# Text and graph embedding, long convolution and top-two expert layer

A Trainium2 kernel in raw Bass, and a series of changes to it. Each change is traced through the code, then its result is given.

The kernel works through 64 sequences of 128 tokens in 16 steps of four, with buffers alternating on `p`. Pool gathers embedding rows; PE transposes and projects them and forms the graph features, while ACT empties PSUM and DVE does the layer norms into `Hs`. During the same steps SP loads each of eight experts' weights into `wst`; ACT and DVE split them into high and low bf16 parts in `blob`, and the parts are stored to DRAM. A long convolution through `toep` follows, then two experts are chosen for each token, and 71 tiles of 256 rows pass through the expert layers and are scatter-added to the output. The engines are ordered by explicit counting semaphores and DVE drains.

## The inputs

The reference program's inputs, by name, type and shape:

~~~text
x: int32 [64, 128]
fside_BSS_adj_cooc: float32 [64, 128, 128]
itok_BS_1_30519: int32 [64, 128]
fside_BSS_adj_het: float32 [64, 128, 128]
itok_BS_0_30521: int32 [64, 128]
fside_BSS_adj_isg: float32 [64, 128, 128]
itok_BS_1_30520: int32 [64, 128]
L0_tok_word_emb: float32 [30522, 192]
L0_tok_pos_emb: float32 [128, 192]
L0_tok_W_cooc: float32 [16, 192]
L0_tok_b_cooc: float32 [16]
L0_tok_W_het: float32 [16, 192]
L0_tok_b_het: float32 [16]
L0_tok_W_isg: float32 [16, 192]
L0_tok_b_isg: float32 [16]
L0_tok_W_proj: float32 [192, 240]
L0_tok_b_proj: float32 [192]
L0_tok_ln_gamma: float32 [192]
L0_tok_ln_beta: float32 [192]
L0_attn_w1: float32 [16, 3]
L0_attn_b1: float32 [16]
L0_attn_w2: float32 [16, 16]
L0_attn_b2: float32 [16]
L0_attn_w3: float32 [192, 16]
L0_attn_b3: float32 [192]
L0_attn_freq: float32 [16]
L0_attn_deltas_abs: float32 [192]
L0_attn_bias: float32 [192]
L0_ffn_Wr: float32 [8, 192]
L0_ffn_Wi: float32 [8, 768, 192]
L0_ffn_bi: float32 [8, 768]
L0_ffn_Wo: float32 [8, 192, 768]
L0_ffn_bo: float32 [8, 192]
~~~

## The kernel

This version passes the check below. Parts that the changes do not touch are left out, as marked.

~~~python
from contextlib import ExitStack
import concourse.bass as bass
from concourse import mybir
B, S, D = 64, 128, 192
V = 30522
GRAPHS, GD = 3, 16
E, F = 8, 768
D0 = 128
D1 = D - D0
PG = D1 + GRAPHS * GD
Q = 4
NQ = B // Q
FC = F // 128
WI, WO = 2 * F, FC * D
WE = WI + WO
UP, DOWN = WI + FC, WO + D
BLOB = UP + DOWN
XROW = 2 * D + 4
TS = 256
NT = (2 * B * S + E * (TS - 1)) // TS
NC = NT * TS // 128
CC = 8
NCH = D // CC
RING = 4
KG = GRAPHS * Q
QG = 4
GRP = QG * Q
NG = NQ // QG
XR = D // D1
HC = D // 2
PIECES = ((0, 8), (8, 24), (32, 32))
GROUPS = ((0, 32), (32, 32))
HALF = B // 2
W3 = 3
WB = 2
ROUNDS = -(-NT // WB)
FIRST = 3
AHEAD = 5
RX = 6
RY = 4
TG = 16
TB = B // TG
PICKS = 2 * TB
ID_0 = float((127 + 7 - B) * S)
NFFT = 2 * S
EPS_TOK, EPS_LN = 1e-12, 1e-5
TWO_PI = 6.283185307179586
C1 = 6.28125
C2 = 0.0019350051879882812
C3 = TWO_PI - C1 - C2
MAGIC = 12582912.0
SPARE = 2 * TS
LATE = 8
def tower(nc, t, out):
    fp32, bf16, i32, u32 = mybir.dt.float32, mybir.dt.bfloat16, mybir.dt.int32, mybir.dt.uint32
    ALU, ACT, AX = mybir.AluOpType, mybir.ActivationFunctionType, mybir.AxisListType
    ctx = ExitStack()
    with ctx:
        def sb(name, shape, dt=fp32):
            return ctx.enter_context(nc.sbuf_tensor(name, shape, dt))
        def sem(name):
            return ctx.enter_context(nc.semaphore(name))
        def repeat(ap, at, n):
            dims = [list(d) for d in ap.ap]
            dims.insert(at, [0, n])
            return bass.AP(tensor=ap.tensor, offset=ap.offset, ap=dims)
        def reverse(ap):
            dims = [list(d) for d in ap.ap]
            step, n = dims[-1]
            dims[-1] = [-step, n]
            return bass.AP(tensor=ap.tensor, offset=ap.offset + step * (n - 1), ap=dims)
        def after(eng, semaphore, value):
            if not isinstance(value, int) or value > 0:
                eng.wait_ge(semaphore, value)
        def steps(eng, n, body, first=1, last=0):
            for it in range(first):
                body(it)
            with eng.Fori(first, n - last) as it:
                body(it)
            for it in range(n - last, n):
                body(it)
        out_rows = out[0:B * S, :].rearrange("(b s) d -> b s d", s=S)
        kpad_d = nc.dram_tensor("kpad_d", (D, NFFT), fp32).ap()
        xtab_d = nc.dram_tensor("xtab_d", (B * S, XROW // 2), fp32).ap()
        blob_d = nc.dram_tensor("blob_d", (E, 128, BLOB), fp32).ap()
        def parts(room):
            up_w, down_w = room[:, 0:UP], room[:, UP:BLOB]
            return (up_w[:, 0:WI // 2].bitcast(bf16), up_w[:, WI // 2:WI].bitcast(bf16), up_w[:, WI:UP],
                    down_w[:, 0:WO // 2].bitcast(bf16), down_w[:, WO // 2:WO].bitcast(bf16), down_w[:, WO:DOWN])
        ident = sb("ident", [128, 128])
        identb = sb("identb", [128, 128], bf16)
        tri = sb("tri", [128, 128], bf16)
        ones_b = sb("ones_b", [128, 128], bf16)
        zero_f = sb("zero_f", [128, 2, D])
        iota_f = sb("iota_f", [128, 256])
        iota_r = sb("iota_r", [128, NC, 2], bf16)
        cst = sb("cst", [128, 128 + 128 + 256 + 128 + 1 + NC + 2 * TG])
        powers = cst[:, 641 + NC:641 + NC + 2 * TG].rearrange("p (k g) -> p k g", k=2)
        mean_w = sb("mean_w", [128, Q])
        cs = sb("cs", [128, 2, KG])
        ids_i = sb("ids_i", [128, 1 + GRAPHS, B], i32)
        wp0 = sb("wp0", [128, D])
        wp1 = sb("wp1", [PG, D])
        posb = sb("posb", [128, D])
        scale_shift = sb("scale_shift", [128, 2 * D])
        gamma, beta = scale_shift[:, 0:D], scale_shift[:, D:2 * D]
        wg = sb("wg", [128, 2, GRAPHS, 128])
        gbias = sb("gbias", [128, 1])
        wr = sb("wr", [128, XR, 128])
        onesf = sb("onesf", [128, E])
        junk = sb("junk", [128, 1])
        filt = sb("filt", [128, 2, 4])
        net = sb("net", [16, 16 + D + 3 + 16 + S])
        w2T, w3T, net_cols = net[:, 0:16], net[:, 16:16 + D], net[:, 16 + D:19 + D]
        w1T, net_z = net[0:3, 19 + D:35 + D], net[0:3, 35 + D:35 + D + S]
        kT = sb("kT", [128, 2, NFFT])
        emb_g = sb("emb_g", [128, 2, Q, D])
        ev_g = sb("ev_g", [128, 2, GRAPHS, Q, D])
        adj_s = sb("adj_s", [128, 2, GRAPHS, Q, 128])
        gt_s = sb("gt_s", [128, 2, KG])
        xt0 = sb("xt0", [128, 2, Q * 128])
        xt1 = sb("xt1", [128, 2, Q * 128])
        ys = sb("ys", [128, 2, Q, D])
        stats = sb("stats", [128, GRP, 6])
        mv = sb("mv", [128, GRP, 2])
        rs = sb("rs", [128, 3, HALF])
        ln1 = sb("ln1", [128, Q])
        ln2 = sb("ln2", [128, 2, 2, Q])
        ln3 = sb("ln3", [128, 2, B])
        Hs = sb("Hs", [128, B, D])
# ... lines 131 to 137 left out
        U = U_room[:, 0:D * B]
# ... lines 139 to 155 left out
        def carve(n):
            at[0] += n
            assert at[0] <= 2 * GRAPHS * Q * D
            return rt[:, at[0] - n:at[0]]
# ... lines 160 to 163 left out
        def of_group(room, g):
            first, n = GROUPS[g]
            return room[:, E * first:E * (first + n)].rearrange("p (e b) -> p e b", e=E)
# ... lines 167 to 186 left out
        def sums(i):
            return bank[5 + i // 2][:, (i % 2) * NC:(i % 2 + 1) * NC]
# ... lines 189 to 191 left out
        def carve_h(n):
            at_h[0] += n
            assert at_h[0] <= D * B
            return flat[:, at_h[0] - n:at_h[0]]
        hf = [carve_h(FC * TS).rearrange("p (f n) -> p f n", f=FC) for _ in range(W3)]
        hh = [carve_h(FC * TS // 2).bitcast(bf16).rearrange("p (f n) -> p f n", f=FC) for _ in range(W3)]
        hl = [carve_h(FC * TS // 2).bitcast(bf16).rearrange("p (f n) -> p f n", f=FC) for _ in range(W3)]
        yo = carve_h(RY * 2 * D).rearrange("p (a h d) -> p a h d", a=RY, h=2)
        xg_f = blob[:, 0:RX * XROW].rearrange("p (a h x) -> p a h x", a=RX, h=2)
        xs = wst[:, 0:2 * 2 * D].bitcast(bf16).rearrange("p (a h x) -> p a h x", a=2, h=2)
        xgT = wst[:, 4 * D:4 * D + W3 * 3 * TS // 2].bitcast(bf16).rearrange("p (a c n) -> p a c n", a=W3, c=3)
        wk = sb("wk", [128, W3, 2])
        bank = [ctx.enter_context(nc.psum_tensor(f"bank{i}", [128, 512], fp32)) for i in range(8)]
        loaded = sem("loaded")
        ids_in = sem("ids_in")
        cast_done = sem("cast_done")
        filt_step = sem("filt_step")
        filt_in = sem("filt_in")
        filt_arg = sem("filt_arg")
        kpad_stored = sem("kpad_stored")
        kready = sem("kready")
# ... lines 213 to 218 left out
        ev_in = [[sem(f"ev_in{p}{j}") for j in range(GRAPHS)] for p in range(2)]
        pool_turn = sem("pool_turn")
        sp_turn = sem("sp_turn")
        summed = sem("summed")
        colsum = sem("colsum")
        cs_ready = sem("cs_ready")
        emb_t = sem("emb_t")
        xt_ready = sem("xt_ready")
        gvec = sem("gvec")
        gt_ready = sem("gt_ready")
        gfeat = sem("gfeat")
        gfeat_ready = sem("gfeat_ready")
        proj = sem("proj")
        proj_read = sem("proj_read")
        ln_ready = sem("ln_ready")
        rows_done = sem("rows_done")
        moments_done = sem("moments_done")
        w_in = sem("w_in")
        w_hi = sem("w_hi")
# ... lines 238 to 284 left out
        N_LOADS = 17
        def landed_by(q):
            return 16 * (q // 2 + 1)
        def store_expert(eng, e):
            eng.wait_ge(w_lo, e + 1)
            eng.dma_start(blob_d[bass.ds(e, 1), :, :].rearrange("e p x -> p (e x)"), blob[:, :]).then_inc(w_out, 16)
        @block.sync
        def _(sp):
            n = [0]
            def load(dst, src):
                n[0] += 1
                sp.dma_start(dst, src).then_inc(loaded, 16)
            sp.dma_start(ids_i[:, :, :], t["ids"].rearrange("p (j b) -> p j b", j=1 + GRAPHS)).then_inc(ids_in, 16)
            load(cst[:, :], t["cst"])
            load(wp0[:, :], t["WpT"][0:D0, :])
# ... lines 300 to 317 left out
            assert n[0] == N_LOADS, n[0]
            def load_adj(i, p):
                for j in range(GRAPHS):
                    sp.dma_start(adj_s[:, p, j, :, :].rearrange("p r h -> p (r h)"),
                                 t["adj"][j][bass.ds(i * Q, Q), :, :].rearrange("b (c r) h -> (b c) (r h)", r=Q)).then_inc(adj_in[p], 16)
            def load_expert(e):
                sp.dma_start(wst[:, :], t["wsrc"][bass.ds(e, 1), :, :].rearrange("e p x -> p (e x)")).then_inc(w_in, 16)
                bi, bo = parts(blob)[2], parts(blob)[5]
                sp.dma_start(bi, t["bi"][bass.ds(e, 1), :, :].rearrange("e p x -> p (e x)")).then_inc(w_in, 16)
                sp.dma_start(bo,
                              t["bo"][bass.ds(e, 1), :, :].rearrange("e o x -> o (e x)").to_broadcast([128, D])).then_inc(w_in, 16)
            load_adj(0, 0)
            load_adj(1, 1)
            load_expert(0)
            with sp.Fori(0, NQ // 2 - 1) as it:
                for p in range(2):
                    sp.wait_ge(colsum, 2 * it + p + 1)
                    load_adj(2 * it + p + 2, p)
                sp.wait_ge(w_out, 16 * (it + 1))
                sp.sem_inc(sp_turn, 1)
                load_expert(it + 1)
            sp.wait_ge(kready, 2)
            sp.dma_start(kpad_d[0:D0, :], kT[:, 0, :]).then_inc(kpad_stored, 16)
            sp.dma_start(kpad_d[D0:D, :], kT[0:D1, 1, :]).then_inc(kpad_stored, 16)
            sp.wait_ge(kpad_stored, 32)
            def load_toep(c, s):
                src = bass.AP(tensor=kpad_d.tensor, offset=c * (CC * NFFT), ap=[[1, 128], [NFFT, CC], [1, 128]])
                sp.dma_start(toep[:, s, :, :], src).then_inc(toep_in[s], 16)
            sp.wait_ge(gvec, NQ)
            for s in range(RING):
                load_toep(s, s)
            store_expert(sp, E - 1)
            with sp.Fori(1, NCH // RING) as it:
                for s in range(RING):
                    sp.wait_ge(turned, it * RING + s + 1 - RING)
                    load_toep(it * RING + s, s)
            def store_rows(g):
                sp.dma_start(out_rows[bass.ds(g * GRP, GRP), :, :].rearrange("b s d -> s b d"),
                             Hs[:, bass.ds(g * GRP, GRP), :]).then_inc(h_out, 16)
            def store_inputs(g):
                sp.wait_ge(wts_done, g // 2 + 1)
                sp.sem_inc(sp_turn, 1)
                sp.wait_ge(ln_done, QG * (g + 1))
                sp.sem_inc(sp_turn, 1)
                sp.dma_start(xtab_d[bass.ds(g * (GRP * S), GRP * S), :].rearrange("(b s) x -> s b x", s=S),
                             xrow_f[:, bass.ds(g * GRP, GRP), :]).then_inc(xrow_out, 16)
# ... lines 364 to 369 left out
            for g in range(NG):
                store_inputs(g)
            sp.wait_ge(w_out, 16 * E)
            sp.wait_ge(xrow_out, 16 * NG)
            sp.wait_ge(eid_done, 1)
            def expert(q):
                return sp.value_load(eid[0:1, bass.ds(q, 1)], min_val=0, max_val=E - 1)
            def load_up(e, w):
                sp.dma_start(wbuf[w][:, 0:UP], blob_d[bass.ds(e, 1), :, 0:UP].rearrange("e p x -> p (e x)")).then_inc(wi_in[w], 16)
            def load_down(e, w):
                sp.dma_start(wbuf[w][:, UP:BLOB], blob_d[bass.ds(e, 1), :, UP:BLOB].rearrange("e p x -> p (e x)")).then_inc(wo_in[w], 16)
# ... lines 381 to 383 left out
            def reload_up(q, w):
                e, held = expert(q), expert(q - WB)
                sp.wait_ge(gelu, FC // 2 * (q - WB + 1))
                sp.sem_inc(sp_turn, 1)
                with sp.If(e != held):
                    load_up(e, w)
                with sp.Else():
                    sp.sem_inc(wi_in[w], 16)
            def reload_down(q, w):
                e, held = expert(q), expert(q - WB)
                sp.wait_ge(biased, q - WB + 1)
                sp.sem_inc(sp_turn, 1)
                with sp.If(e != held):
                    load_down(e, w)
                with sp.Else():
                    sp.sem_inc(wo_in[w], 16)
            def reload(it):
                for w in range(WB):
                    q = WB * it + w
                    if isinstance(q, int) and q >= NT:
                        break
                    reload_up(q, w)
                    if not (isinstance(q, int) and q == WB):
                        reload_down(q - 1, 1 - w)
# ... lines 408 to 417 left out
        def _(pool):
            def gathers(i):
                p = i % 2
                if i > 0:
                    pool.wait_ge(ev_in[1 - p][0], 16 * Q * ((i - 1) // 2 + 1))
                after(pool, emb_t, i - 1)
                for b in range(Q):
                    pool.indirect_dma_start(emb_g[:, p, b, :], None, t["word_emb"],
                                            bass.IndirectOffsetOnAxis(ap=ids_i[:, 0, i * Q + b:i * Q + b + 1], axis=0)).then_inc(emb_in[p], 16)
                after(pool, gvec, i - 1)
                for j in range(GRAPHS):
                    if j == 2:
                        pool.wait_ge(emb_in[p], 16 * Q * (i // 2 + 1))
                    elif i > 0:
                        pool.wait_ge(ev_in[1 - p][j + 1], 16 * Q * ((i - 1) // 2 + 1))
                    for b in range(Q):
                        pool.indirect_dma_start(ev_g[:, p, j, b, :], None, t["word_emb"],
                                                bass.IndirectOffsetOnAxis(ap=ids_i[:, 1 + j, i * Q + b:i * Q + b + 1], axis=0)).then_inc(ev_in[p][j], 16)
            pool.wait_ge(ids_in, 16)
            for i in range(NQ):
                gathers(i)
            for c in range(D0 // CC, NCH):
                k = c * CC - D0
                pool.wait_ge(conv_read, c + 1)
                nc.gpsimd.tensor_copy(rest_h[:, :, k:k + CC], Hs[:, :, c * CC:(c + 1) * CC]).then_inc(rest_done, 1)
            def fetch(q):
                after(pool, hid, q - RX + 1)
                for h in range(2):
                    pool.indirect_dma_start(xg_f[:, q % RX, h, :], None, xtab_d,
                                            bass.IndirectOffsetOnAxis(ap=id_g[:, 2 * q + h:2 * q + h + 1], axis=0)).then_inc(xg_in[q % RX], 16)
            def add_rows(q):
                before = held[q] if q in held else landed_by(q - 1)
                for h in range(2):
                    if q > 1:
                        pool.wait_ge(scat[h][q % 2], landed_by(q - 2))
                    if q > 0:
                        pool.wait_ge(scat[h][(q - 1) % 2], before)
                        pool.sem_inc(pool_turn, 1)
                pool.wait_ge(yo_ready, q + 1)
                for h in range(2):
                    pool.indirect_dma_start(out, bass.IndirectOffsetOnAxis(ap=id_s[:, 2 * q + h:2 * q + h + 1], axis=0), yo[:, q % RY, h, :], None,
                                            compute_op=ALU.add).then_inc(scat[h][q % 2], 16)
            pool.wait_ge(xrow_out, 16 * NG)
            pool.wait_ge(w_out, 16 * E)
            pool.wait_ge(ids_done, 1)
            for q in range(FIRST):
                fetch(q)
            held = {NT - LATE + k: pool.value_load(late[0:1, k:k + 1], min_val=landed_by(NT - LATE - 3), max_val=landed_by(NT - 2)) for k in range(LATE)}
            pool.wait_ge(h_out, 16 * (NG + 1))
            fetched = FIRST
            for q in range(NT):
# ... lines 469 to 476 left out
        def _(pe):
            mm = nc.tensor.matmul
            pe.wait_ge(loaded, 16 * N_LOADS)
            mm(bank[7][0:16, 0:128], w1T, net_z, start=True, stop=True).then_inc(filt_step, 1)
            nc.tensor.transpose(bank[1][:, 0:128], pos[:, 0:D0], cst[:, 0:128])
            nc.tensor.transpose(bank[1][0:D1, 128:256], pos[:, D0:D], cst[:, 0:128]).then_inc(pos_t, 1)
            pe.wait_ge(pos_ts, 1)
            mm(bank[2][:, 0:D], posT0[:, :], wp0[:, :], start=True, stop=False)
            mm(bank[2][:, 0:D], posT1[:, :], wp1[0:D1, :], start=False, stop=True).then_inc(pos_t, 1)
            pe.wait_ge(cast_done, 1)
            for r in range(XR):
# ... lines 488 to 490 left out
            def filter_layer(n):
                pe.wait_ge(filt_in, n)
                if n == 1:
                    mm(bank[7][0:16, 128:256], w2T, sinb[:, 3, :], start=True, stop=True).then_inc(filt_step, 1)
                else:
                    mm(bank[7][:, 256:384], w3T[:, 0:D0], sinb[:, 4, :], start=True, stop=True)
                    mm(bank[7][0:D1, 384:512], w3T[:, D0:D], sinb[:, 4, :], start=True, stop=True).then_inc(filt_step, 1)
                    pe.wait_ge(kready, 2)
            def column_means(i, p):
                pe.wait_ge(summed, i + 1)
                after(pe, cs_ready, i)
                for j in range(GRAPHS):
                    k = p * KG + j * Q
                    last = mm(bank[0][:, k:k + Q], adj_s[:, p, j, 0, :], mean_w[:, :], start=True, stop=True)
                last.then_inc(colsum, 1)
            def turn_embeddings(it, i, p):
                after(pe, xt_ready, i)
                pe.wait_ge(emb_in[p], 16 * Q * (it + 1))
                for b in range(Q):
                    nc.tensor.transpose(bank[1][:, b * 128:(b + 1) * 128], emb_g[:, p, b, 0:D0], ident[:, :])
                    last = nc.tensor.transpose(bank[2][0:D1, b * 128:(b + 1) * 128], emb_g[:, p, b, D0:D], ident[:, :])
                last.then_inc(emb_t, 1)
            def graph_vectors(it, i, p):
                pe.wait_ge(cs_ready, i + 1)
                after(pe, gfeat_ready, i)
                for j in range(GRAPHS):
                    pe.wait_ge(ev_in[p][j], 16 * Q * (it + 1))
                    for b in range(Q):
                        k = j * Q + b
                        mm(bank[3][:, k:k + 1], ev_g[:, p, j, b, 0:D0], cs[:, p, k:k + 1], start=True, stop=True)
                        last = mm(bank[3][:, 16 + k:17 + k], ev_g[:, p, j, b, D - 128:D], cs[:, p, k:k + 1], start=True, stop=True)
                last.then_inc(gvec, 1)
            def graph_features(i):
                pe.wait_ge(gt_ready, i + 1)
                for j in range(GRAPHS):
                    for c in range(2):
                        last = mm(bank[3][:, 256:256 + Q], wg[:, c, j, :], gt_s[:, c, j * Q:(j + 1) * Q],
                                  start=j == 0 and c == 0, stop=j == GRAPHS - 1 and c == 1)
                last.then_inc(gfeat, 1)
            def project(i, p):
                after(pe, proj_read, i - 1)
                pe.wait_ge(gfeat_ready, i + 1)
                for b in range(Q):
                    ps = bank[4 + 2 * p + b // 2][:, (b % 2) * D:(b % 2 + 1) * D]
                    mm(ps, xt0[:, p, b * 128:(b + 1) * 128], wp0[:, :], start=True, stop=False)
                    last = mm(ps, xt1[0:PG, p, b * 128:(b + 1) * 128], wp1[:, :], start=False, stop=True)
                last.then_inc(proj, 1)
            def pair(it):
                for p in range(2):
                    i = 2 * it + p
                    opening = isinstance(it, int) and it == 0
                    turn_embeddings(it, i, p)
                    if not (isinstance(i, int) and i == NQ - 1):
                        column_means(i + 1, 1 - p)
                    graph_vectors(it, i, p)
                    graph_features(i)
                    if opening and p == 1:
                        filter_layer(2)
                    project(i, p)
                    if opening and p == 0:
                        filter_layer(1)
            column_means(0, 0)
            steps(pe, NQ // 2, pair, last=1)
            pe.wait_ge(rows_done, NQ)
            def chunk(it, s):
                c = it * RING + s
                pe.wait_ge(turned, c + 1)
                for k in range(CC):
                    n = 2 if k < CC - 1 else 1
                    last = mm(bank[6 + s % 2][:, k * B:(k + n) * B], tp[:, s % 2, k, :],
                              Ut[:, bass.ds(c * CC + k, n), :].rearrange("p c b -> p (c b)"), start=True, stop=True)
                last.then_inc(conv, 1)
# ... lines 563 to 570 left out
            def turn_quad(i):
# ... lines 572 to 575 left out
                for h in range(Q // 2):
                    b = i * Q + 2 * h
                    if i == 0 and h == 0:
                        pe.wait_ge(rest_done, NCH - D0 // CC)
                    for c, part in enumerate((Hs[:, b, 0:D0], Hs[:, b + 1, 0:D0], rest_h[:, b:b + 2, :].rearrange("p b d -> p (b d)"))):
                        c += XR * h
# ... lines 582 to 628 left out
            def idle_passes(n):
                for _ in range(n):
                    mm(bank[2][:, 0:128], zero_b, identb[:, :], start=True, stop=True)
# ... lines 632 to 635 left out
            def turn_rows(q):
                pe.wait_ge(x_lo, q + 1)
                for h in range(2):
                    for c in range(3):
                        last = nc.tensor.transpose(xT_ps[:, c * TS + h * 128:c * TS + h * 128 + 128],
                                                   xs[:, q % 2, h, c * 128:(c + 1) * 128], identb[:, :])
                last.then_inc(xg_t, 1)
# ... lines 643 to 685 left out
        def _(act):
            f = nc.scalar.activation
            act.wait_ge(pos_t, 1)
            f(posT0[:, :], bank[1][:, 0:128], ACT.Copy)
            f(posT1[:, :], bank[1][0:D1, 128:256], ACT.Copy).then_inc(pos_ts, 1)
            def filter_sine(n):
                act.wait_ge(filt_arg, n + 1)
                f(sinb[:, 3 + n, :], sinb[:, 2, :], ACT.Sin).then_inc(filt_in, 1)
            def filter_decay():
                trow = cst[:, 512:640]
                f(dec[:, 0, :], trow, ACT.Exp, scale=filt[:, 0, 3:4])
                f(dec[0:D1, 1, :], trow[0:D1, :], ACT.Exp, scale=filt[0:D1, 1, 3:4]).then_inc(dec_done, 1)
            filter_sine(0)
            act.wait_ge(cast_done, 1)
            act.wait_ge(loaded, 16 * N_LOADS)
            def column_copy(i, p):
                act.wait_ge(colsum, i + 1)
                after(act, gvec, i - 1)
                f(cs[:, p, :], bank[0][:, p * KG:(p + 1) * KG], ACT.Copy).then_inc(cs_ready, 1)
            def embedding_copy(i, p):
                act.wait_ge(emb_t, i + 1)
                after(act, proj, i - 1)
                f(xt0[:, p, :], bank[1][:, :], ACT.Copy)
                f(xt1[0:D1, p, :], bank[2][0:D1, :], ACT.Copy).then_inc(xt_ready, 1)
            def graphs(i, p):
                act.wait_ge(gvec, i + 1)
                f(gt_s[:, 0, :], bank[3][:, 0:KG], ACT.Copy)
                f(gt_s[:, 1, :], bank[3][:, 16:16 + KG], ACT.Copy).then_inc(gt_ready, 1)
                act.wait_ge(gfeat, i + 1)
                f(xt1[D1:PG, p, :].rearrange("p (b s) -> p b s", b=Q), repeat(bank[3][D1:PG, 256:256 + Q], 2, 128), ACT.Relu,
                  bias=gbias[D1:PG, :]).then_inc(gfeat_ready, 1)
            def normal(i, p):
                act.wait_ge(ln_ready, i + 1)
                for b in range(Q):
                    last = f(Ut[:, :, bass.ds(i * Q + b, 1)].rearrange("p c b -> p (c b)"),
                             Hs[:, bass.ds(i * Q + b, 1), :].rearrange("p b d -> p (b d)"), ACT.Identity,
                             scale=ln2[:, p, 0, b:b + 1], bias=ln2[:, p, 1, b:b + 1])
                last.then_inc(rows_done, 1)
            def split_hi(e):
                act.wait_ge(w_in, 48 * (e + 1))
                f(parts(blob)[0], wst[:, 0:WI], ACT.Copy)
                f(parts(blob)[3], wst[:, WI:WE], ACT.Copy).then_inc(w_hi, 1)
            def pairs(it):
                for p in range(2):
                    i = 2 * it + p
                    embedding_copy(i, p)
                    if not (isinstance(i, int) and i == NQ - 1):
                        column_copy(i + 1, 1 - p)
                    graphs(i, p)
                    if isinstance(i, int) and i == 0:
                        filter_decay()
                        filter_sine(1)
                    if p:
                        split_hi(it)
                    if not (isinstance(i, int) and i == 0):
                        normal(i - 1, 1 - p)
                if not (isinstance(it, int) and it > 0):
                    store_expert(act, it)
            column_copy(0, 0)
            steps(act, NQ // 2, pairs, last=1)
            def turn(it, s):
                act.wait_ge(toep_in[s], 16 * (it + 1))
                after(act, conv, it * RING + s - 1)
                f(tp[:, s % 2, :, :], reverse(toep[:, s, :, :]), ACT.Copy).then_inc(turned, 1)
            turn(0, 0)
            turn(0, 1)
            normal(NQ - 1, 1)
            for s in range(2, RING):
                turn(0, s)
# ... lines 755 to 757 left out
            def seeds(k):
                first, n = PIECES[k]
                b = slice(first, first + n)
                act.wait_ge(var_ready, k + 1)
                f(seed[:, 1, b], seed[:, 0, b], ACT.Sqrt, scale=-2.0).then_inc(seed_ready, 1)
            def turned_for(b):
                return max(0, min(NQ, -(-((b + 1) * XROW // 2 - 72 * B) // (Q * D1))))
            def row_part(b):
                if b % Q == 0:
                    act.wait_ge(moments_done, next(k for k, (first, n) in enumerate(PIECES) if b < first + n) + 1)
                last = f(xrow_f[:, b, 0:D], Hs[:, b, :], ACT.Identity, scale=ln3[:, 0, b:b + 1], bias=ln3[:, 1, b:b + 1])
                if b % Q == Q - 1:
                    last.then_inc(ln_done, 1)
            def turned_parts(i):
                p = i % 2
                src = (bank[1], bank[2]) if p == 0 else (bank[5], bank[6])
                act.wait_ge(xn_t, i + 1)
                after(act, logits, i - 1)
                f(xnT[:, p, 0:4, :], src[0][:, :].rearrange("p (c n) -> p c n", c=4), ACT.Copy)
                f(xnT[:, p, 4:6, :], src[1][:, 0:256].rearrange("p (c n) -> p c n", c=2), ACT.Copy).then_inc(xnT_ready, 1)
            def gap_exp(h):
                act.wait_ge(gap_ready, h + 1)
                b = slice(h * HALF, (h + 1) * HALF)
                f(wsm[:, 1, b], wsm[:, 0, b], ACT.Exp).then_inc(exp_done, 1)
# ... lines 782 to 798 left out
            for g in range(TG):
                act.wait_ge(hot_q_ready, g + 1)
                after(act, pick_used, g - 1)
                for k in range(2):
# ... lines 803 to 805 left out
            def row_hi(q):
                act.wait_ge(xg_in[q % RX], 32 * (q // RX + 1))
                after(act, xg_t, q - 1)
                f(xs[:, q % 2, :, 0:D], xg_f[:, q % RX, :, 0:D], ACT.Copy).then_inc(x_hi, 1)
            row_hi(0)
            act.wait_ge(h_out, 16 * (NG + 1))
            def hidden(q, w):
                bi = parts(wbuf[q % WB])[2]
                for c in range(0, FC, 2):
                    act.wait_ge(up, FC // 2 * q + c // 2 + 1)
                    for d in (c, c + 1):
                        ps = bank[2 + c // 2][:, (d % 2) * TS:(d % 2 + 1) * TS]
# ... lines 818 to 826 left out
        def _(dve):
            v = nc.vector
            fence = dve.drain
            dve.wait_ge(loaded, 16 * N_LOADS)
            v.tensor_copy(ident[:, :], cst[:, 0:128])
            v.tensor_copy(identb[:, :], cst[:, 0:128])
            v.tensor_scalar(tri[:, :], cst[:, 128:256], -1.0, None, ALU.add)
            v.tensor_copy(iota_f[:, :], cst[:, 256:512])
            v.tensor_copy(iota_r[:, :, :], repeat(cst[:, 256:256 + NC], 2, 2))
            v.memset(ones_b[:, :], 1.0)
            v.memset(zero_f[:, :, :], 0.0)
            v.memset(mean_w[:, :], 0.0)
            for h in range(2):
                v.memset(wr[:, h, (1 - h) * E:(2 - h) * E], 0.0)
                v.memset(wr[h * D1:(h + 1) * D1, 2, (1 - h) * E:(2 - h) * E], 0.0)
            v.memset(wr[:, :, 2 * E:128], 0.0)
            v.memset(share_w, 1.0 / D)
            v.memset(onesf[:, :], 1.0)
            v.tensor_scalar(rev_e[:, :], cst[:, 256:256 + E], -1.0, float(E), ALU.mult, ALU.add)
            fence()
            for b in range(Q):
                v.memset(mean_w[b * 128 // Q:(b + 1) * 128 // Q, b:b + 1], 1.0 / 128)
            v.memset(kT[:, :, S:NFFT], 0.0)
            v.memset(wg[0:128 - D1, 1, :, :], 0.0)
            for j in range(GRAPHS):
                for c, first in ((0, 0), (1, 128 - D1)):
                    v.memset(wg[first:128, c, j, 0:D1 + j * GD], 0.0)
                    v.memset(wg[first:128, c, j, D1 + (j + 1) * GD:128], 0.0)
            v.tensor_scalar(filt[:, 0, 3:4], filt[:, 0, 0:1], -1.0, None, ALU.mult)
            v.tensor_scalar(filt[0:D1, 1, 3:4], filt[0:D1, 1, 0:1], -1.0, None, ALU.mult).then_inc(cast_done, 1)
            def filter_argument(n):
                dve.wait_ge(filt_step, n + 1)
                fence()
                v.tensor_scalar(sinb[:, 0, :], bank[7][0:16, n * 128:(n + 1) * 128], net_cols[:, n:n + 1], net_cols[:, 2:3], ALU.add, ALU.mult)
                fence()
                v.tensor_scalar(sinb[:, 1, :], sinb[:, 0, :], 1.0 / TWO_PI, MAGIC, ALU.mult, ALU.add)
                fence()
                v.tensor_scalar(sinb[:, 1, :], sinb[:, 1, :], MAGIC, None, ALU.subtract)
                src = sinb[:, 0, :]
                if n:
                    dve.wait_ge(filt_in, n)
                for c in (C1, C2, C3):
                    fence()
                    v.scalar_tensor_tensor(sinb[:, 2, :], sinb[:, 1, :], -c, src, ALU.mult, ALU.add)
                    src = sinb[:, 2, :]
                fence()
                v.tensor_scalar(sinb[:, 2, :], sinb[:, 2, :], 3.1415925, -3.1415925, ALU.min, ALU.max).then_inc(filt_arg, 1)
            def filter_taps():
                dve.wait_ge(filt_step, 3)
                dve.wait_ge(dec_done, 1)
                for c, n in ((0, D0), (1, D1)):
                    kk = kT[0:n, c, 0:S]
                    v.tensor_scalar(kk, bank[7][0:n, 256 + 128 * c:384 + 128 * c], filt[0:n, c, 1:2], 1.0 / NFFT, ALU.add, ALU.mult)
                    fence()
                    v.tensor_tensor(kk, kk, dec[0:n, c, :], ALU.mult)
                    fence()
                    v.tensor_tensor(kT[0:n, c, S - 1:S], kT[0:n, c, S - 1:S], filt[0:n, c, 2:3], ALU.add).then_inc(kready, 1)
# ... lines 884 to 908 left out
            def aggregate(n):
                fence()
                for b in range(n):
                    v.bn_aggr(mv[:, b, :], stats[:, b, :])
                fence()
            def moments(n, src):
                for b in range(n):
                    v.bn_stats(stats[:, b, :], src(b))
                aggregate(n)
            def rows(i, p):
                dve.wait_ge(proj, i + 1)
                for h in range(Q // 2):
                    last = v.tensor_tensor(ys[:, p, 2 * h:2 * h + 2, :], bank[4 + 2 * p + h][:, 0:2 * D].rearrange("p (b d) -> p b d", b=2),
                                           repeat(posb[:, :], 1, 2), ALU.add)
                last.then_inc(proj_read, 1)
                fence()
                moments(Q, lambda b: ys[:, p, b, :])
                rsqrt(Q, ln1[:, :], EPS_TOK)
                h = lambda b: Hs[:, bass.ds(i * Q + b, 1), :].rearrange("p b d -> p (b d)")
                for b in range(Q):
                    v.scalar_tensor_tensor(ys[:, p, b, :], ys[:, p, b, :], mv[:, b, 0:1], gamma[:, :], ALU.subtract, ALU.mult)
                fence()
                for b in range(Q):
                    v.scalar_tensor_tensor(h(b), ys[:, p, b, :], ln1[:, b:b + 1], beta[:, :], ALU.mult, ALU.add)
                fence()
                moments(Q, h)
                after(dve, rows_done, i - 1)
                rsqrt(Q, ln2[:, p, 0, :], EPS_LN)
                v.scalar_tensor_tensor(ln2[:, p, 1, :], mv[:, 0:Q, 0], -1.0, ln2[:, p, 0, :], ALU.mult, ALU.mult).then_inc(ln_ready, 1)
                fence()
            def split_lo(e):
                dve.wait_ge(w_hi, e + 1)
                hi_up, lo_up, _, hi_down, lo_down, _ = parts(blob)
                v.tensor_tensor(lo_up, wst[:, 0:WI], hi_up, ALU.subtract)
                v.tensor_tensor(lo_down, wst[:, WI:WE], hi_down, ALU.subtract).then_inc(w_lo, 1)
            def row_sums(i, p, turn):
                dve.wait_ge(adj_in[p], 16 * GRAPHS * turn)
                a = adj_s[:, p, :, :, :]
                v.tensor_tensor(a[:, :, 0:2, :], a[:, :, 0:2, :], a[:, :, 2:4, :], ALU.add)
                fence()
                v.tensor_tensor(a[:, :, 0, :], a[:, :, 0, :], a[:, :, 1, :], ALU.add).then_inc(summed, 1)
            row_sums(0, 0, 1)
            row_sums(1, 1, 1)
            filter_argument(0)
            def pairs(it):
                if not (isinstance(it, int) and it == NQ // 2 - 1):
                    row_sums(2 * it + 2, 0, it + 2)
                rows(2 * it, 0)
                if isinstance(it, int) and it == 0:
                    filter_argument(1)
                    filter_taps()
                if not (isinstance(it, int) and it > 0):
                    split_lo(it)
                if not (isinstance(it, int) and it == NQ // 2 - 1):
                    row_sums(2 * it + 3, 1, it + 2)
                rows(2 * it + 1, 1)
            steps(dve, NQ // 2, pairs, last=1)
            split_lo(E - 1)
            fence()
            v.memset(seg[:, :, :], 1.0)
            fence()
            v.memset(seg[:, :, 0:1], 0.0)
            def add_conv(it, s):
                c = it * RING + s
                dve.wait_ge(conv, c + 1)
                h = Hs[:, :, bass.ds(c * CC, CC)]
                v.tensor_tensor(h, h, bank[6 + s % 2][:, :].rearrange("p (c b) -> p b c", b=B), ALU.add).then_inc(conv_read, 1)
            fence()
            def block_stats(r, places):
                for b in places:
                    v.bn_stats(hstats[:, b, r, :], Hs[:, b:b + 1, r * D1:(r + 1) * D1].rearrange("p b d -> p (b d)"))
# ... lines 980 to 1046 left out
            def gaps(h):
                b = slice(h * HALF, (h + 1) * HALF)
                v.tensor_tensor(wsm[:, 0, b], wsm[:, 0, b], ln3[:, 0, b], ALU.mult).then_inc(gap_ready, 1)
# ... lines 1050 to 1099 left out
            def one_hot(out, places, g, width):
                here = places[:, g, :, :].rearrange("p k (m i) -> p (k m) i", i=2)
                return v.tensor_tensor(out, repeat(iota_r[:, 0:width, :], 1, PICKS // 2), repeat(here, 2, width), ALU.is_equal)
# ... lines 1103 to 1144 left out
            def row_lo(q):
                dve.wait_ge(x_hi, q + 1)
                rows, split = xg_f[:, q % RX, :, :], xs[:, q % 2, :, :]
                v.tensor_tensor(split[:, :, D:D + D1], rows[:, :, D0:D], split[:, :, D0:D], ALU.subtract)
                v.tensor_tensor(split[:, :, D + D1:2 * D], rows[:, :, 0:D0], split[:, :, 0:D0], ALU.subtract).then_inc(x_lo, 1)
            def transposed(q, w):
                dve.wait_ge(xg_t, q + 1)
                v.tensor_copy(xgT[:, w, :, :], bank[0][:, :].bitcast(bf16)[:, 0:3 * TS].rearrange("p (c n) -> p c n", c=3)).then_inc(xgT_ready, 1)
            def weights(q, w):
                for h in range(2):
                    v.scalar_tensor_tensor(wk[:, w, h:h + 1], xg_f[:, q % RX, h, D + 1:D + 2], row_k[:, 2 * q + h:2 * q + h + 1],
                                           xg_f[:, q % RX, h, D:D + 1], ALU.mult, ALU.add)
            def split_hidden(q, w, blocks):
                for c in blocks:
                    dve.wait_ge(gelu, FC // 2 * q + c // 2 + 1)
                    last = v.tensor_tensor(hl[w][:, c:c + 2, :], hf[w][:, c:c + 2, :], hh[w][:, c:c + 2, :], ALU.subtract)
                return last
            def bias_out(q):
                w, x = q % W3, q % RY
                for h in range(2):
                    if q >= RY:
                        dve.wait_ge(scat[h][q % 2], landed_by(q - RY))
                dve.wait_ge(down, q + 1)
                v.tensor_tensor(yo[:, x, :, :], bank[5 + w][:, 0:2 * D].rearrange("p (h d) -> p h d", h=2),
                                repeat(parts(wbuf[q % WB])[5], 1, 2), ALU.add).then_inc(biased, 1)
                fence()
                for h in range(2):
                    last = v.tensor_scalar(yo[:, x, h, :], yo[:, x, h, :], wk[:, w, h:h + 1], None, ALU.mult)
                last.then_inc(yo_ready, 1)
            row_lo(0)
            transposed(0, 0)
            dve.wait_ge(h_out, 16 * (NG + 1))
            for q in range(NT):
                weights(q, q % W3)
                if q + 1 < NT:
                    row_lo(q + 1)
                after(dve, down, q - W3 + 1)
                if q == 0:
                    transposed(1, 1)
                split_hidden(q, q % W3, (0, 2))
                if 0 < q < NT - 1:
                    transposed(q + 1, (q + 1) % W3)
                split_hidden(q, q % W3, (4,)).then_inc(hid, 1)
                if q > 0:
                    bias_out(q - 1)
            bias_out(NT - 1)
def kernel(**inputs):
# ... lines 1192 to 1195 left out
    L = "L0_tok_"
# ... lines 1197 to 1200 left out
    cst = np.concatenate([np.eye(128, dtype=np.float32), (r[:, None] < r[None, :]).astype(np.float32),
                          np.tile(np.arange(256, dtype=np.float32), (128, 1)), np.tile(t[::-1], (128, 1)), r[:, None],
# ... lines 1203 to 1229 left out
    for name, x in arrays.items():
        feeds[f"in_{name}"] = np.ascontiguousarray(x)
        handles[name] = nc.dram_tensor(f"in_{name}", x.shape, mybir.dt.from_np(x.dtype), kind="ExternalInput").ap()
    handles["adj"] = [handles[f"adj{j}"] for j in range(GRAPHS)]
    out = nc.dram_tensor("out_0", (B * S + SPARE, D), mybir.dt.float32, kind="ExternalOutput").ap()
# ... lines 1235 to 1238 left out
~~~

## The check

Each version is built for the chip and then run in the instruction-level simulator with its race detector on. The run must end, and the outputs must be finite and agree with the reference within bounds. A version can fail by a data race (a PSUM bank conflict among them), a semaphore race, a deadlock, NaN or inf, wrong values, a read of memory that it has not written, or a refusal by the build. The simulator fills memory that was never written with NaN and refuses most reads of bytes that still belong to an earlier tile.

## Change 1, to the kernel above

This one passes the check and is taken as given; some later changes start from it.

~~~diff
--- before.py
+++ after.py
@@ -701,7 +701,7 @@
             def column_copy(i, p):
                 act.wait_ge(colsum, i + 1)
                 after(act, gvec, i - 1)
-                f(cs[:, p, :], bank[0][:, p * KG:(p + 1) * KG], ACT.Copy).then_inc(cs_ready, 1)
+                f(cs[:, p, 0:KG], bank[0][:, p * KG:(p + 1) * KG], ACT.Copy).then_inc(cs_ready, 1)
             def embedding_copy(i, p):
                 act.wait_ge(emb_t, i + 1)
                 after(act, proj, i - 1)
~~~

## Change 2, on top of change 1

~~~diff
--- before.py
+++ after.py
@@ -97,7 +97,8 @@
         cst = sb("cst", [128, 128 + 128 + 256 + 128 + 1 + NC + 2 * TG])
         powers = cst[:, 641 + NC:641 + NC + 2 * TG].rearrange("p (k g) -> p k g", k=2)
         mean_w = sb("mean_w", [128, Q])
-        cs = sb("cs", [128, 2, KG])
+        cs = sb("cs", [128, 2, KG + 32])
+        pick_b = sb("pick_b", [128, Q])
         ids_i = sb("ids_i", [128, 1 + GRAPHS, B], i32)
         wp0 = sb("wp0", [128, D])
         wp1 = sb("wp1", [PG, D])
@@ -118,6 +119,7 @@
         ev_g = sb("ev_g", [128, 2, GRAPHS, Q, D])
         adj_s = sb("adj_s", [128, 2, GRAPHS, Q, 128])
         gt_s = sb("gt_s", [128, 2, KG])
+        gsum = [ev_g[:, p, 0, 0:GRAPHS, :].rearrange("p b d -> p (b d)") for p in range(2)]
         xt0 = sb("xt0", [128, 2, Q * 128])
         xt1 = sb("xt1", [128, 2, Q * 128])
         ys = sb("ys", [128, 2, Q, D])
@@ -225,6 +227,8 @@
         emb_t = sem("emb_t")
         xt_ready = sem("xt_ready")
         gvec = sem("gvec")
+        gsum_ready = sem("gsum_ready")
+        gpick = sem("gpick")
         gt_ready = sem("gt_ready")
         gfeat = sem("gfeat")
         gfeat_ready = sem("gfeat_ready")
@@ -343,7 +347,7 @@
             def load_toep(c, s):
                 src = bass.AP(tensor=kpad_d.tensor, offset=c * (CC * NFFT), ap=[[1, 128], [NFFT, CC], [1, 128]])
                 sp.dma_start(toep[:, s, :, :], src).then_inc(toep_in[s], 16)
-            sp.wait_ge(gvec, NQ)
+            sp.wait_ge(gpick, NQ)
             for s in range(RING):
                 load_toep(s, s)
             store_expert(sp, E - 1)
@@ -424,7 +428,7 @@
                 for b in range(Q):
                     pool.indirect_dma_start(emb_g[:, p, b, :], None, t["word_emb"],
                                             bass.IndirectOffsetOnAxis(ap=ids_i[:, 0, i * Q + b:i * Q + b + 1], axis=0)).then_inc(emb_in[p], 16)
-                after(pool, gvec, i - 1)
+                after(pool, gpick, i - 1)
                 for j in range(GRAPHS):
                     if j == 2:
                         pool.wait_ge(emb_in[p], 16 * Q * (i // 2 + 1))
@@ -515,11 +519,24 @@
                 after(pe, gfeat_ready, i)
                 for j in range(GRAPHS):
                     pe.wait_ge(ev_in[p][j], 16 * Q * (it + 1))
+                    if j == 2:
+                        after(pe, proj_read, i - 1)
+                    n = min(D, 512 - j * D)
                     for b in range(Q):
                         k = j * Q + b
-                        mm(bank[3][:, k:k + 1], ev_g[:, p, j, b, 0:D0], cs[:, p, k:k + 1], start=True, stop=True)
-                        last = mm(bank[3][:, 16 + k:17 + k], ev_g[:, p, j, b, D - 128:D], cs[:, p, k:k + 1], start=True, stop=True)
+                        rows = slice(32 * b, 32 * b + 32)
+                        last = mm(bank[3][rows, j * D:j * D + n], cs[:, p, k:k + 32], ev_g[:, p, j, b, 0:n], start=True, stop=True)
+                for b in range(Q):
+                    k = 2 * Q + b
+                    last = mm(bank[5 + 2 * p][32 * b:32 * b + 32, 2 * D:3 * D - n], cs[:, p, k:k + 32], ev_g[:, p, 2, b, n:D], start=True, stop=True)
                 last.then_inc(gvec, 1)
+            def graph_columns(i, p):
+                pe.wait_ge(gsum_ready, i + 1)
+                for j in range(GRAPHS):
+                    for c, first in ((0, 0), (1, D - 128)):
+                        last = mm(bank[3][:, 16 * c + j * Q:16 * c + (j + 1) * Q], gsum[p][:, j * D + first:j * D + first + 128], pick_b[:, :],
+                                  start=True, stop=True)
+                last.then_inc(gpick, 1)
             def graph_features(i):
                 pe.wait_ge(gt_ready, i + 1)
                 for j in range(GRAPHS):
@@ -543,6 +560,7 @@
                     if not (isinstance(i, int) and i == NQ - 1):
                         column_means(i + 1, 1 - p)
                     graph_vectors(it, i, p)
+                    graph_columns(i, p)
                     graph_features(i)
                     if opening and p == 1:
                         filter_layer(2)
@@ -709,6 +727,10 @@
                 f(xt1[0:D1, p, :], bank[2][0:D1, :], ACT.Copy).then_inc(xt_ready, 1)
             def graphs(i, p):
                 act.wait_ge(gvec, i + 1)
+                n = 3 * D - 512
+                f(gsum[p][:, 0:512], bank[3][:, :], ACT.Copy)
+                f(gsum[p][:, 512:3 * D], bank[5 + 2 * p][:, 2 * D:2 * D + n], ACT.Copy).then_inc(gsum_ready, 1)
+                act.wait_ge(gpick, i + 1)
                 f(gt_s[:, 0, :], bank[3][:, 0:KG], ACT.Copy)
                 f(gt_s[:, 1, :], bank[3][:, 16:16 + KG], ACT.Copy).then_inc(gt_ready, 1)
                 act.wait_ge(gfeat, i + 1)
@@ -836,6 +858,8 @@
             v.memset(ones_b[:, :], 1.0)
             v.memset(zero_f[:, :, :], 0.0)
             v.memset(mean_w[:, :], 0.0)
+            v.memset(pick_b[:, :], 0.0)
+            v.memset(cs[:, :, :], 0.0)
             for h in range(2):
                 v.memset(wr[:, h, (1 - h) * E:(2 - h) * E], 0.0)
                 v.memset(wr[h * D1:(h + 1) * D1, 2, (1 - h) * E:(2 - h) * E], 0.0)
@@ -846,6 +870,7 @@
             fence()
             for b in range(Q):
                 v.memset(mean_w[b * 128 // Q:(b + 1) * 128 // Q, b:b + 1], 1.0 / 128)
+                v.memset(pick_b[b * 128 // Q:b * 128 // Q + 1, b:b + 1], 1.0)
             v.memset(kT[:, :, S:NFFT], 0.0)
             v.memset(wg[0:128 - D1, 1, :, :], 0.0)
             for j in range(GRAPHS):
~~~

The change makes `cs` the stationary operand in `graph_vectors`, copies the sums to `gsum` over `ev_g`, and picks columns with `pick_b`. Two things are to be checked: whether the spill into `bank[5 + 2 * p]` is kept apart from every other access to that bank, `filter_argument` on `bank[7]` included, and whether `gsum` is written and read only while no gather or matmul uses those bytes.

The spill takes columns `2 * D:3 * D - n`, 384 to 447, and at `p = 1` it lands in `bank[7]`. In the first pair `filter_layer(1)` writes `bank[7][0:16, 128:256]` and raises `filt_step` to 2; DVE reads that block in `filter_argument(1)`, behind `rows(0, 0)`. PE goes on to step 1. There `column_means` needs `summed` at 3, which DVE raises before `rows(0, 0)`. `graph_vectors` needs `cs_ready` 2 and `gfeat_ready` 1, which ACT raises ahead of `filter_sine(1)`, and Pool's `ev_in`. The line meant for DVE, `after(pe, proj_read, i - 1)`, has value 0 and emits no wait.

So the `b = 0` matmul may write partitions 0-31 of `bank[7]` while DVE reads partitions 0-15. The columns differ, but the Trainium skill's page "PSUM — Partial Sum Buffer" makes two engines on one bank and quadrant a collision. ACT's copy from that bank stands behind `filter_sine(1)`, which waits for `filt_arg` at 2, so it follows DVE's read; the matmul has no such wait.

`gsum` is written after `gvec` at `i + 1`, and the gather of step `i + 2` waits for `gpick` at `i + 1`; that place holds.

Verdict: it fails with a data race.

Result: the version failed with a data race.

~~~text
PsumBankConflict: PSUM bank conflict (core 0): DVE READ(bank7) and the earlier PE WRITE(bank7) both use PSUM bank 7, partitions 0-31, and nothing orders them: the earlier instruction is PE instruction #83 and engine DVE is only synchronized with PE instructions through #59. Two engines may not access one 2048-byte PSUM bank within the same 32-partition quadrant at the same time, reads included and whether or not their bytes overlap (here partitions 0-31 on PE and 0-15 on DVE): the bank is one single-ported RAM per partition and the hardware does not arbitrate. On trn2 the NEFF runs to completion and NRT reports TRAINIUM_NC_ERROR_TYPE_PSUM_COLLISION (NRT_EXEC_COMPLETED_WITH_ERR, code 1004), a colliding read can return corrupted data and a colliding Activation or DVE write is mostly dropped; measured for every pairing of a PE write, an Activation read or write and a DVE read or write in one block, clean across quadrants and across banks. Order the two with a semaphore wait, or put them on different banks. (neuron-cc's scheduler fences such pairs, in a pass concourse does not run; Tile serializes the accesses to each PSUM bank.)
[cut]
~~~

## Change 3, to the kernel above

~~~diff
--- before.py
+++ after.py
@@ -329,13 +329,24 @@
             load_adj(0, 0)
             load_adj(1, 1)
             load_expert(0)
-            with sp.Fori(0, NQ // 2 - 1) as it:
+            with sp.Fori(0, E // 2 - 1) as it:
                 for p in range(2):
                     sp.wait_ge(colsum, 2 * it + p + 1)
                     load_adj(2 * it + p + 2, p)
-                sp.wait_ge(w_out, 16 * (it + 1))
-                sp.sem_inc(sp_turn, 1)
-                load_expert(it + 1)
+                    sp.wait_ge(w_out, 16 * (2 * it + p + 1))
+                    sp.sem_inc(sp_turn, 1)
+                    load_expert(2 * it + p + 1)
+            sp.wait_ge(colsum, E - 1)
+            load_adj(E, 0)
+            sp.wait_ge(w_out, 16 * (E - 1))
+            sp.sem_inc(sp_turn, 1)
+            load_expert(E - 1)
+            sp.wait_ge(colsum, E)
+            load_adj(E + 1, 1)
+            with sp.Fori(E // 2, NQ // 2 - 1) as it:
+                for p in range(2):
+                    sp.wait_ge(colsum, 2 * it + p + 1)
+                    load_adj(2 * it + p + 2, p)
             sp.wait_ge(kready, 2)
             sp.dma_start(kpad_d[0:D0, :], kT[:, 0, :]).then_inc(kpad_stored, 16)
             sp.dma_start(kpad_d[D0:D, :], kT[0:D1, 1, :]).then_inc(kpad_stored, 16)
@@ -346,7 +357,6 @@
             sp.wait_ge(gvec, NQ)
             for s in range(RING):
                 load_toep(s, s)
-            store_expert(sp, E - 1)
             with sp.Fori(1, NCH // RING) as it:
                 for s in range(RING):
                     sp.wait_ge(turned, it * RING + s + 1 - RING)
@@ -725,24 +735,31 @@
                 act.wait_ge(w_in, 48 * (e + 1))
                 f(parts(blob)[0], wst[:, 0:WI], ACT.Copy)
                 f(parts(blob)[3], wst[:, WI:WE], ACT.Copy).then_inc(w_hi, 1)
-            def pairs(it):
+            def pairs(it, prepared):
                 for p in range(2):
                     i = 2 * it + p
                     embedding_copy(i, p)
                     if not (isinstance(i, int) and i == NQ - 1):
                         column_copy(i + 1, 1 - p)
+                    if not (prepared or isinstance(i, int) and i == 0):
+                        store_expert(act, i - 1)
                     graphs(i, p)
                     if isinstance(i, int) and i == 0:
+                        split_hi(0)
                         filter_decay()
                         filter_sine(1)
-                    if p:
-                        split_hi(it)
                     if not (isinstance(i, int) and i == 0):
                         normal(i - 1, 1 - p)
-                if not (isinstance(it, int) and it > 0):
-                    store_expert(act, it)
+                    if not (prepared or isinstance(i, int) and i == 0):
+                        split_hi(i)
             column_copy(0, 0)
-            steps(act, NQ // 2, pairs, last=1)
+            pairs(0, False)
+            with act.Fori(1, E // 2) as it:
+                pairs(it, False)
+            store_expert(act, E - 1)
+            with act.Fori(E // 2, NQ // 2 - 1) as it:
+                pairs(it, True)
+            pairs(NQ // 2 - 1, True)
             def turn(it, s):
                 act.wait_ge(toep_in[s], 16 * (it + 1))
                 after(act, conv, it * RING + s - 1)
@@ -950,20 +967,28 @@
             row_sums(0, 0, 1)
             row_sums(1, 1, 1)
             filter_argument(0)
-            def pairs(it):
+            def pairs(it, prepared):
+                if not (prepared or isinstance(it, int) and it == 0):
+                    split_lo(2 * it - 1)
                 if not (isinstance(it, int) and it == NQ // 2 - 1):
                     row_sums(2 * it + 2, 0, it + 2)
                 rows(2 * it, 0)
                 if isinstance(it, int) and it == 0:
+                    split_lo(0)
                     filter_argument(1)
                     filter_taps()
-                if not (isinstance(it, int) and it > 0):
-                    split_lo(it)
+                if not (prepared or isinstance(it, int) and it == 0):
+                    split_lo(2 * it)
                 if not (isinstance(it, int) and it == NQ // 2 - 1):
                     row_sums(2 * it + 3, 1, it + 2)
                 rows(2 * it + 1, 1)
-            steps(dve, NQ // 2, pairs, last=1)
+            pairs(0, False)
+            with dve.Fori(1, E // 2) as it:
+                pairs(it, False)
             split_lo(E - 1)
+            with dve.Fori(E // 2, NQ // 2 - 1) as it:
+                pairs(it, True)
+            pairs(NQ // 2 - 1, True)
             fence()
             v.memset(seg[:, :, :], 1.0)
             fence()
~~~

The change prepares one expert per step `i` over the first `E` steps, and moves the last store from SP to ACT. Two things are to be checked: whether the waits on `w_out`, `w_hi`, `w_lo`, `colsum` and `adj_in` across SP, ACT and DVE form no cycle, and whether each expert is loaded, split and stored once, with `wst` and `blob` free before reuse.

At step `i` ACT stores expert `i - 1` and later calls `split_hi(i)`. DVE's order is `split_lo` of `m`, `row_sums` of `m + 3`, `rows` of `m + 1`. The store needs `w_lo` at `i`: `split_lo` of `i - 1` follows `rows` of `i - 1`, which need `proj` at `i`, and `w_hi` at `i`, both from earlier steps. `row_sums` of `i + 1`, ahead of those rows, needs a `load_adj` that SP reaches past `w_out` at `16 * (i - 1)`, from ACT's step `i - 1`. `split_lo(0)` precedes `filter_taps`, whose `filt_step` 3 needs `graphs` of step 1, behind the store of expert 0. Every wait points backwards, so no circle closes.

SP loads expert 0 before its loop, 1 to 6 in three trips and 7 after. ACT splits 0 and 1 in `pairs(0, False)` and 2 to 7 in its loop; it stores 0, then 1 to 6, then 7, so `w_out` ends at 128, which is `16 * E`. DVE splits 0 to 6, then `E - 1`. Each later `load_expert` waits for the previous store, itself behind both splits, so `wst` and `blob` are free.

Verdict: it passes the check.

Result: the version passed the check.

## Change 4, on top of change 1

~~~diff
--- before.py
+++ after.py
@@ -97,7 +97,8 @@
         cst = sb("cst", [128, 128 + 128 + 256 + 128 + 1 + NC + 2 * TG])
         powers = cst[:, 641 + NC:641 + NC + 2 * TG].rearrange("p (k g) -> p k g", k=2)
         mean_w = sb("mean_w", [128, Q])
-        cs = sb("cs", [128, 2, KG])
+        cs = sb("cs", [128, 2, KG + 32])
+        pick_b = sb("pick_b", [128, Q])
         ids_i = sb("ids_i", [128, 1 + GRAPHS, B], i32)
         wp0 = sb("wp0", [128, D])
         wp1 = sb("wp1", [PG, D])
@@ -118,6 +119,7 @@
         ev_g = sb("ev_g", [128, 2, GRAPHS, Q, D])
         adj_s = sb("adj_s", [128, 2, GRAPHS, Q, 128])
         gt_s = sb("gt_s", [128, 2, KG])
+        gsum = [ev_g[:, p, 0, 0:GRAPHS, :].rearrange("p b d -> p (b d)") for p in range(2)]
         xt0 = sb("xt0", [128, 2, Q * 128])
         xt1 = sb("xt1", [128, 2, Q * 128])
         ys = sb("ys", [128, 2, Q, D])
@@ -225,6 +227,8 @@
         emb_t = sem("emb_t")
         xt_ready = sem("xt_ready")
         gvec = sem("gvec")
+        gsum_ready = sem("gsum_ready")
+        gpick = sem("gpick")
         gt_ready = sem("gt_ready")
         gfeat = sem("gfeat")
         gfeat_ready = sem("gfeat_ready")
@@ -343,7 +347,7 @@
             def load_toep(c, s):
                 src = bass.AP(tensor=kpad_d.tensor, offset=c * (CC * NFFT), ap=[[1, 128], [NFFT, CC], [1, 128]])
                 sp.dma_start(toep[:, s, :, :], src).then_inc(toep_in[s], 16)
-            sp.wait_ge(gvec, NQ)
+            sp.wait_ge(gpick, NQ)
             for s in range(RING):
                 load_toep(s, s)
             store_expert(sp, E - 1)
@@ -424,7 +428,7 @@
                 for b in range(Q):
                     pool.indirect_dma_start(emb_g[:, p, b, :], None, t["word_emb"],
                                             bass.IndirectOffsetOnAxis(ap=ids_i[:, 0, i * Q + b:i * Q + b + 1], axis=0)).then_inc(emb_in[p], 16)
-                after(pool, gvec, i - 1)
+                after(pool, gpick, i - 1)
                 for j in range(GRAPHS):
                     if j == 2:
                         pool.wait_ge(emb_in[p], 16 * Q * (i // 2 + 1))
@@ -515,11 +519,24 @@
                 after(pe, gfeat_ready, i)
                 for j in range(GRAPHS):
                     pe.wait_ge(ev_in[p][j], 16 * Q * (it + 1))
+                    if j == 2:
+                        after(pe, proj_read, i)
+                    n = min(D, 512 - j * D)
                     for b in range(Q):
                         k = j * Q + b
-                        mm(bank[3][:, k:k + 1], ev_g[:, p, j, b, 0:D0], cs[:, p, k:k + 1], start=True, stop=True)
-                        last = mm(bank[3][:, 16 + k:17 + k], ev_g[:, p, j, b, D - 128:D], cs[:, p, k:k + 1], start=True, stop=True)
+                        rows = slice(32 * b, 32 * b + 32)
+                        last = mm(bank[3][rows, j * D:j * D + n], cs[:, p, k:k + 32], ev_g[:, p, j, b, 0:n], start=True, stop=True)
+                for b in range(Q):
+                    k = 2 * Q + b
+                    last = mm(bank[5][32 * b:32 * b + 32, 2 * D:3 * D - n], cs[:, p, k:k + 32], ev_g[:, p, 2, b, n:D], start=True, stop=True)
                 last.then_inc(gvec, 1)
+            def graph_columns(i, p):
+                pe.wait_ge(gsum_ready, i + 1)
+                for j in range(GRAPHS):
+                    for c, first in ((0, 0), (1, D - 128)):
+                        last = mm(bank[3][:, 16 * c + j * Q:16 * c + (j + 1) * Q], gsum[p][:, j * D + first:j * D + first + 128], pick_b[:, :],
+                                  start=True, stop=True)
+                last.then_inc(gpick, 1)
             def graph_features(i):
                 pe.wait_ge(gt_ready, i + 1)
                 for j in range(GRAPHS):
@@ -543,6 +560,7 @@
                     if not (isinstance(i, int) and i == NQ - 1):
                         column_means(i + 1, 1 - p)
                     graph_vectors(it, i, p)
+                    graph_columns(i, p)
                     graph_features(i)
                     if opening and p == 1:
                         filter_layer(2)
@@ -709,6 +727,10 @@
                 f(xt1[0:D1, p, :], bank[2][0:D1, :], ACT.Copy).then_inc(xt_ready, 1)
             def graphs(i, p):
                 act.wait_ge(gvec, i + 1)
+                n = 3 * D - 512
+                f(gsum[p][:, 0:512], bank[3][:, :], ACT.Copy)
+                f(gsum[p][:, 512:3 * D], bank[5][:, 2 * D:2 * D + n], ACT.Copy).then_inc(gsum_ready, 1)
+                act.wait_ge(gpick, i + 1)
                 f(gt_s[:, 0, :], bank[3][:, 0:KG], ACT.Copy)
                 f(gt_s[:, 1, :], bank[3][:, 16:16 + KG], ACT.Copy).then_inc(gt_ready, 1)
                 act.wait_ge(gfeat, i + 1)
@@ -836,6 +858,8 @@
             v.memset(ones_b[:, :], 1.0)
             v.memset(zero_f[:, :, :], 0.0)
             v.memset(mean_w[:, :], 0.0)
+            v.memset(pick_b[:, :], 0.0)
+            v.memset(cs[:, :, :], 0.0)
             for h in range(2):
                 v.memset(wr[:, h, (1 - h) * E:(2 - h) * E], 0.0)
                 v.memset(wr[h * D1:(h + 1) * D1, 2, (1 - h) * E:(2 - h) * E], 0.0)
@@ -846,6 +870,7 @@
             fence()
             for b in range(Q):
                 v.memset(mean_w[b * 128 // Q:(b + 1) * 128 // Q, b:b + 1], 1.0 / 128)
+                v.memset(pick_b[b * 128 // Q:b * 128 // Q + 1, b:b + 1], 1.0)
             v.memset(kT[:, :, S:NFFT], 0.0)
             v.memset(wg[0:128 - D1, 1, :, :], 0.0)
             for j in range(GRAPHS):
~~~

The change makes `cs` stationary in `graph_vectors`, spills the last columns to `bank[5]`, copies the sums into `gsum` over `ev_g`, and picks columns with `pick_b`. Two things are to be checked: whether the wait for `proj_read` at `i` keeps the spill clear of `rows` reading `bank[5]` without a deadlock, and whether `gsum` overwrites `ev_g` only after its matmuls and before the next gather.

`rows` reads `bank[4 + 2 * p + h]`, so it reads `bank[5]` at even steps only; the spill writes its columns 384 to 447 at every step. `after(pe, proj_read, i)` proves the reads of steps 0 to `i - 1`, which covers the last reader for either parity. ACT's copy follows `gvec`, and PE's next write there, by `project` or a spill, waits for `gfeat_ready` at `i + 1`, raised after that copy. `proj_read` at `i` needs `project` of the step before. For odd `i` those rows precede `split_lo(it)`; for even `i` they follow one whose `split_hi` stands behind `graphs` of step `i - 1`, and at step 2 also `filter_taps`, whose `filt_step` 3 comes from PE's step 1. No circle closes.

`gsum` covers 576 columns of `ev_g`. ACT writes them after `gvec` at `i + 1`, raised by the last matmul of `graph_vectors`; the Trainium skill's page "TensorE: Matmul & The Clock Gate" has matmuls complete in program order. `graph_columns` waits for `gsum_ready` and raises `gpick`, and the gather of step `i + 2` waits for `gpick` at `i + 1`. The memsets of `cs` and `pick_b` precede `cast_done`, so every column read is written.

Verdict: it passes the check.

Result: the version passed the check.
